# A change to a kernel

A Trainium2 kernel in raw Bass. Each change is traced through the code before it is run; then its result is given, and at the end why.

## The inputs

From the reference program:

~~~python
kernel_name = 'mk_dlrm_tower_d1_rec_r8_8f63c8'
~~~

The reference program's inputs, by name, type and shape:

~~~text
r_dense_features: float32 [2048, 128]
ids: int32 [2048, 26]
tbl_0: float32 [1250, 128]
tbl_1: float32 [1000, 128]
tbl_2: float32 [1250, 128]
tbl_3: float32 [12500, 128]
tbl_4: float32 [1250, 128]
tbl_5: float32 [1000, 128]
tbl_6: float32 [125000, 128]
tbl_7: float32 [1000, 128]
tbl_8: float32 [1250, 128]
tbl_9: float32 [1000, 128]
tbl_10: float32 [12500, 128]
tbl_11: float32 [1250, 128]
tbl_12: float32 [1250, 128]
tbl_13: float32 [1250, 128]
tbl_14: float32 [1250, 128]
tbl_15: float32 [1250, 128]
tbl_16: float32 [1250, 128]
tbl_17: float32 [1000, 128]
tbl_18: float32 [1250, 128]
tbl_19: float32 [1250, 128]
tbl_20: float32 [1000, 128]
tbl_21: float32 [1250, 128]
tbl_22: float32 [1000, 128]
tbl_23: float32 [12500, 128]
tbl_24: float32 [1000, 128]
tbl_25: float32 [1000, 128]
W_top1: float32 [607, 512]
b_top1: float32 [512]
W_top2: float32 [512, 256]
b_top2: float32 [256]
W_top3: float32 [256, 1]
~~~

## The kernel

This version passes the check below.

~~~python
from contextlib import ExitStack
import numpy as np
import concourse.bass as bass
from concourse import mybir
F32, F32R, I32 = mybir.dt.float32, mybir.dt.float32r, mybir.dt.int32
ALU = mybir.AluOpType
P = 128
BATCH, D, FEATURES = 2048, 128, 26
TILES = BATCH // P
PER_BLOCK = 2
BLOCKS = TILES // PER_BLOCK
LAST = BLOCKS - 1
COLS = PER_BLOCK * P
VECTORS = FEATURES + 1
HALF = (VECTORS - 1) // 2
PAIRS = VECTORS * HALF
H1, H2 = 512, 256
LAYER1, LAYER2 = H1 // P, H2 // P
LAYERS = LAYER1 + LAYER2 + 1
FIRST_OUTS, LAST_OUTS = range(1), range(1, LAYER1)
PRODUCT_FEATURES = [1, 5, 7, 9, 17, 20, 22, 24]
ROW_FEATURES = [f for f in range(FEATURES) if f not in PRODUCT_FEATURES]
N_ROW, N_PRODUCT = len(ROW_FEATURES), len(PRODUCT_FEATURES)
SLOT_VECTORS = [0] + [f + 1 for f in ROW_FEATURES] + [f + 1 for f in PRODUCT_FEATURES]
PRODUCT_SLOT = 1 + N_ROW
TABLE_ROWS = 1000
CHUNKS = -(-TABLE_ROWS // P)
ROWS_K = TABLE_ROWS // CHUNKS
ROWS_SPRAY = ROWS_K - ROWS_K % 16
HOT = 3
HIGH, LOW = range(2)
SPREAD = 2
SPREADS = N_PRODUCT // SPREAD
SPREAD_PLACES = 2
PART_PAIRS = [(HIGH, HIGH), (HIGH, LOW), (LOW, HIGH)]
GROUPS = [list(range(a, min(a + 4, PRODUCT_SLOT))) for a in range(0, PRODUCT_SLOT, 4)]
N_GROUPS = len(GROUPS)
EVEN_GROUPS, ODD_GROUPS = (N_GROUPS + 1) // 2, N_GROUPS // 2
IN_QUAD = 4
QUADS = P // IN_QUAD
PER_BANK = 4
FILLS = QUADS // PER_BANK
DOT_BANKS = 3
SQUARE = IN_QUAD * VECTORS
WINDOW = 32
SHARE = 2
WRAPPED = VECTORS + HALF
WRAP_SPRAY = 16
F_PER_K = P // HALF
K_PAIRS = F_PER_K * HALF
K_TILES = 1 + PAIRS // K_PAIRS
SCRATCH_STORES = 2 * IN_QUAD
HIDDEN_LOADS = K_TILES - 1
WEIGHT_LOADS = 7
AGAIN_LOADS = 4
WEIGHT_SPLITS = 3
SPLIT_AFTER = 5
def pair_rows():
    at = {}
    for a in range(VECTORS):
        for b in range(a + 1, VECTORS):
            at[a, b] = D + len(at)
    rows = []
    for f in range(VECTORS):
        for k in range(1, HALF + 1):
            pair = SLOT_VECTORS[f], SLOT_VECTORS[(f + k) % VECTORS]
            rows.append(at[min(pair), max(pair)])
    return rows
def build(nc, dense, ids, ids_by_feature, tables, W1, b1, W2, b2, W3, y):
    with ExitStack() as ctx:
        def sb(name, shape, dt=F32):
            return ctx.enter_context(nc.sbuf_tensor(name, shape, dt))
        def sb_split(name, shape):
            with nc.sbuf_tensor("whole_" + name, shape, F32) as whole:
                pass
            low = sb("low_" + name, shape, F32R)
            return whole, [sb("high_" + name, shape, F32R), low]
        def sem(name):
            return ctx.enter_context(nc.semaphore(name))
        def bank(name):
            return ctx.enter_context(nc.psum_tensor(name, [P, 512], F32))
        all_ids = sb("all_ids", [P, TILES, FEATURES], I32)
        tile_ids = sb("tile_ids", [P, PER_BLOCK, FEATURES], I32)
        spread_ids = sb("spread_ids", [P, SPREAD_PLACES, SPREAD, COLS], I32)
        rows = sb("rows", [P, PER_BLOCK, PRODUCT_SLOT, D])
        whole_tables, parts = sb_split("tables", [P, N_PRODUCT, CHUNKS, D])
        with nc.sbuf_tensor("last_weights", [P, HOT * CHUNKS * COLS], F32) as last_weights:
            pass
        one_hot = sb("one_hot", [P, HOT, CHUNKS, COLS], F32R)
        chunk_row = sb("chunk_row", [P, CHUNKS])
        identity = sb("identity", [P, P])
        combined = sb("combined", [P, PER_BLOCK, P, WINDOW])
        ahead = sb("ahead", [P, N_PRODUCT, P])
        dots = sb("dots", [P, SHARE * VECTORS, PER_BLOCK * QUADS])
        whole0, hidden0 = sb_split("hidden0", [P, K_TILES, COLS])
        whole1, hidden1 = sb_split("hidden1", [P, LAYER1, COLS])
        hidden2 = sb("hidden2", [P, LAYER2, PER_BLOCK, P])
        whole_w1, w1 = sb_split("w1", [P, K_TILES, H1])
        whole_w2, w2 = sb_split("w2", [P, LAYER1, H2])
        w3 = sb("w3", [P, LAYER2])
        bias1 = sb("bias1", [P, LAYER1])
        bias2 = sb("bias2", [P, LAYER2])
        y_sb = sb("y_sb", [P, TILES])
        w1_again = whole1[:].rearrange("p k s -> p (k s)")[:, 0:H1]
        last_w1 = last_weights[:, 0:K_TILES * H1].rearrange("p (k n) -> p k n", k=K_TILES)
        last_w1_again = last_weights[:, K_TILES * H1:(K_TILES + 1) * H1]
        last_w2 = last_weights[:, (K_TILES + 1) * H1:(K_TILES + 1) * H1 + LAYER1 * H2].rearrange("p (k n) -> p k n", k=LAYER1)
        scratch = nc.dram_tensor("scratch", (WINDOW, WRAPPED, IN_QUAD, PER_BLOCK * QUADS), F32).ap()
        turned = [bank(f"turned{i}") for i in range(2)]
        looked_up = [bank(f"looked_up{i}") for i in range(2)]
        group_bank = [turned[0], turned[1], looked_up[0], looked_up[1], turned[0]]
        dot_bank = [bank("dot_bank0"), bank("dot_bank1"), turned[1]]
        mlp_bank = [bank(f"mlp_bank{i}") for i in range(2)]
        layer1_bank = mlp_bank + looked_up
        ids_loaded = sem("ids_loaded")
        spread_loaded = [sem(f"spread_loaded{i}") for i in range(SPREAD_PLACES)]
        weights_loaded = sem("weights_loaded")
        weights_folded = sem("weights_folded")
        weights_high = sem("weights_high")
        weights_split = sem("weights_split")
        last_weights_loaded = sem("last_weights_loaded")
        last_weights_folded = sem("last_weights_folded")
        zeros_cleared = sem("zeros_cleared")
        pairs_may_split = sem("pairs_may_split")
        pairs_high = sem("pairs_high")
        pairs_split = sem("pairs_split")
        hidden1_high = sem("hidden1_high")
        hidden1_split = sem("hidden1_split")
        dense_high = sem("dense_high")
        table_loaded = [sem(f"table_loaded{n}") for n in range(N_PRODUCT)]
        high_part_made = sem("high_part_made")
        table_split = sem("table_split")
        identity_cleared = sem("identity_cleared")
        constants_ready = sem("constants_ready")
        tile_may_start = sem("tile_may_start")
        ids_copied = sem("ids_copied")
        tile_ids_ready = sem("tile_ids_ready")
        gathered = [[sem(f"gathered{u}_{g}") for g in range(N_GROUPS)] for u in range(PER_BLOCK)]
        dense_loaded = [sem(f"dense_loaded{u}") for u in range(PER_BLOCK)]
        one_hot_ready = sem("one_hot_ready")
        product_done = sem("product_done")
        product_copied = sem("product_copied")
        ahead_moved = sem("ahead_moved")
        turned_done = sem("turned_done")
        even_copied = sem("even_copied")
        odd_copied = sem("odd_copied")
        dense_kept = sem("dense_kept")
        dots_done = sem("dots_done")
        dots_copied = sem("dots_copied")
        dots_may_change = sem("dots_may_change")
        scratch_stored = sem("scratch_stored")
        hidden_loaded = [sem(f"hidden_loaded{k}") for k in range(HIDDEN_LOADS)]
        scratch_left = sem("scratch_left")
        layer_done = sem("layer_done")
        layer_copied = sem("layer_copied")
        y_stored = sem("y_stored")
        block = ctx.enter_context(nc.Block())
        TURNS = PER_BLOCK * N_GROUPS
        DOT_FILLS = PER_BLOCK * FILLS
        ids_by_tile = ids.rearrange("(p t) f -> p t f", t=TILES)
        dense_by_tile = dense.rearrange("(p t) d -> p t d", t=TILES)
        def columns(ap, only):
            if only is None:
                return ap
            return ap.rearrange("k (j u i) -> k u j i", j=IN_QUAD, u=PER_BLOCK)[:, only]
        def vectors(u):
            return combined[:, u, :, 0:VECTORS]
        def tile_columns(ap, only):
            return ap[:, 0:COLS] if only is None else ap[:, 0:P]
        @block.sync
        def _(sp):
            def load_dense(m, u):
                sp.dma_start(rows[:, u, 0:1, :],
                             dense_by_tile[:, bass.ds(m * PER_BLOCK + u, 1), :]).then_inc(dense_loaded[u], 16)
            def load_spread_ids(m, q):
                i = q % SPREAD_PLACES
                sp.dma_start(spread_ids[:, i], ids_by_feature[bass.ds(m, 1), q * SPREAD:(q + 1) * SPREAD, :].rearrange(
                    "m f s -> m (f s)").to_broadcast([P, SPREAD * COLS]).rearrange(
                    "p (f s) -> p f s", f=SPREAD)).then_inc(spread_loaded[i], 16)
            def load_table(n):
                t = tables[PRODUCT_FEATURES[n]]
                t = t.rearrange("(p c) d -> p c d", c=CHUNKS)
                for a, b in ((0, ROWS_SPRAY), (ROWS_SPRAY, ROWS_K)):
                    sp.dma_start(whole_tables[a:b, n, :, :], t[a:b]).then_inc(table_loaded[n], 16)
            def load_weights(to_w1, to_again, to_w2, loaded):
                sp.dma_start(to_w1[:, 0, :], W1[0:D, :]).then_inc(loaded, 16)
                sp.dma_start(to_again, W1[D + PAIRS:D + PAIRS + D, :]).then_inc(loaded, 16)
                sp.dma_start(to_w1[0:K_PAIRS, 1:K_TILES, :],
                             W1[D:D + PAIRS, :].rearrange("(k p) n -> p k n", p=K_PAIRS)).then_inc(loaded, 16)
                sp.dma_start(to_w2, W2.rearrange("(k p) n -> p k n", p=P)).then_inc(loaded, 16)
            def next_spread_ids(m, spreads):
                for q in spreads:
                    sp.wait_ge(one_hot_ready, m * N_PRODUCT + (q - SPREAD_PLACES + 1) * SPREAD)
                    load_spread_ids(m + q // SPREADS, q % SPREADS)
            def next_dense(m, u):
                sp.wait_ge(turned_done, m * TURNS + (u + 1) * N_GROUPS)
                load_dense(m + 1, u)
            def through_scratch(n, fills, first, only):
                s = slice(0, PER_BLOCK * QUADS) if only is None else slice(only * QUADS, (only + 1) * QUADS)
                if not first:
                    for k in range(HIDDEN_LOADS):
                        sp.wait_ge(hidden_loaded[k], n * 16)
                        sp.sem_inc(scratch_left, 1)
                sp.wait_ge(dots_copied, fills)
                for j in range(IN_QUAD):
                    c = j % SHARE * VECTORS
                    sp.dma_start(scratch[:, 1:VECTORS, j, s],
                                 dots[WINDOW * j:WINDOW * (j + 1), c + 1:c + VECTORS, s]).then_inc(scratch_stored, 16)
                    r = VECTORS - WRAP_SPRAY
                    sp.dma_start(scratch[r:VECTORS, VECTORS:WRAPPED, j, s],
                                 dots[WINDOW * j + r:WINDOW * j + VECTORS, c:c + HALF, s]).then_inc(scratch_stored, 16)
                sp.wait_ge(scratch_stored, (n + 1) * SCRATCH_STORES * 16)
                if not first:
                    sp.wait_ge(layer_done, (n - 1) * LAYERS + LAYER1)
                for k in range(HIDDEN_LOADS):
                    step = WRAPPED + 1
                    at = step * F_PER_K * k + 1
                    own = scratch.rearrange("f g j s -> (f g) j s")[at:at + step * F_PER_K, :, s]
                    if only is None:
                        own = own.rearrange("(f k) j s -> f k (j s)", k=step)[:, 0:HALF]
                        sp.dma_start(whole0[0:K_PAIRS, 1 + k, :], own).then_inc(hidden_loaded[k], 16)
                    else:
                        to = whole0[0:K_PAIRS, 1 + k, :].rearrange("p (j u i) -> p j u i", j=IN_QUAD, u=PER_BLOCK)
                        own = own.rearrange("(f k) j s -> f k j s", k=step)[:, 0:HALF]
                        sp.dma_start(to[:, :, only, :], own).then_inc(hidden_loaded[k], 16)
            sp.dma_start(all_ids[:], ids_by_tile).then_inc(ids_loaded, 16)
            load_spread_ids(0, 0)
            load_table(0)
            load_spread_ids(0, 1)
            for n in range(1, HOT):
                load_table(n)
            load_dense(0, 0)
            next_spread_ids(0, range(SPREAD_PLACES, SPREAD_PLACES + 1))
            for n in range(HOT, N_PRODUCT):
                load_table(n)
            next_spread_ids(0, range(SPREAD_PLACES + 1, SPREADS + SPREAD_PLACES))
            load_dense(0, 1)
            load_weights(whole_w1, w1_again, whole_w2[:], weights_loaded)
            with nc.allow_non_contiguous_dma(reason="a few hundred words of biases, once"):
                sp.dma_start(w3[:], W3.rearrange("(k p) o -> p (k o)", p=P)).then_inc(weights_loaded, 16)
                sp.dma_start(bias1[:], b1.rearrange("(k p) -> p k", p=P)).then_inc(weights_loaded, 16)
                sp.dma_start(bias2[:], b2.rearrange("(k p) -> p k", p=P)).then_inc(weights_loaded, 16)
            def steady(m, first):
                next_dense(m, 0)
                next_spread_ids(m + 1, range(SPREAD_PLACES, SPREADS + SPREAD_PLACES))
                next_dense(m, 1)
                through_scratch(m, (m + 1) * DOT_FILLS, first, None)
            steady(0, True)
            with sp.Fori(1, BLOCKS - 2) as m:
                steady(m, False)
            next_dense(LAST - 1, 0)
            next_spread_ids(LAST, range(SPREAD_PLACES, SPREADS))
            sp.wait_ge(product_done, BLOCKS * N_PRODUCT)
            load_weights(last_w1, last_w1_again, last_w2, last_weights_loaded)
            next_dense(LAST - 1, 1)
            through_scratch(LAST - 1, LAST * DOT_FILLS, False, None)
            through_scratch(LAST, LAST * DOT_FILLS + FILLS, False, 0)
            through_scratch(LAST + 1, BLOCKS * DOT_FILLS, False, 1)
            sp.wait_ge(layer_copied, (BLOCKS + 1) * LAYERS)
            sp.dma_start(y.rearrange("(p t) o -> p (t o)", t=TILES), y_sb[:]).then_inc(y_stored, 16)
            sp.wait_ge(y_stored, 16)
        @block.gpsimd
        def _(pool):
            def gather_tile(m, u, first):
                if not first:
                    pool.wait_ge(turned_done, (m - 1) * TURNS + (u + 1) * N_GROUPS)
                    pool.sem_inc(tile_may_start, 1)
                nc.gpsimd.tensor_copy(tile_ids[:, u, :], all_ids[:, bass.ds(m * PER_BLOCK + u, 1), :].rearrange(
                    "p t f -> p (t f)")).then_inc(ids_copied, 1)
                pool.wait_ge(ids_copied, m * PER_BLOCK + u + 1)
                pool.sem_inc(tile_ids_ready, 1)
                for g, slots in enumerate(GROUPS):
                    for slot in slots:
                        if slot == 0:
                            continue
                        f = ROW_FEATURES[slot - 1]
                        nc.gpsimd.indirect_dma_start(
                            rows[:, u, slot, :], None, tables[f][:, :],
                            bass.IndirectOffsetOnAxis(ap=tile_ids[:, u, f:f + 1], axis=0)).then_inc(gathered[u][g], 16)
            nc.gpsimd.memset(identity[:], 0.0).then_inc(identity_cleared, 1)
            nc.gpsimd.memset(combined[:, :, :, VECTORS:], 0.0).then_inc(zeros_cleared, 1)
            nc.gpsimd.iota(chunk_row[:], pattern=[[1, CHUNKS]], base=0, channel_multiplier=CHUNKS,
                           allow_small_or_imprecise_dtypes=True).then_inc(constants_ready, 1)
            pool.wait_ge(identity_cleared, 1)
            nc.gpsimd.affine_select(out=identity[:], in_=identity[:], compare_op=ALU.not_equal, fill=1.0, base=0,
                                    pattern=[[-1, P]], channel_multiplier=1).then_inc(constants_ready, 1)
            pool.wait_ge(ids_loaded, 16)
            for u in range(PER_BLOCK):
                gather_tile(0, u, True)
            with pool.Fori(1, BLOCKS) as m:
                for u in range(PER_BLOCK):
                    gather_tile(m, u, False)
        @block.tensor
        def _(pe):
            def look_up_products(m, first):
                for n in range(N_PRODUCT):
                    pe.wait_ge(one_hot_ready, m * N_PRODUCT + n + 1)
                    if first:
                        pe.wait_ge(table_split, n + 1)
                    if n >= 2:
                        pe.wait_ge(product_copied, m * N_PRODUCT + n - 1)
                    for part in (HIGH, LOW):
                        for c in range(CHUNKS):
                            last = nc.tensor.matmul(looked_up[n % 2][:, 0:COLS], parts[part][0:ROWS_K, n, c, :],
                                                    one_hot[0:ROWS_K, n % HOT, c, :],
                                                    start=(part == HIGH and c == 0),
                                                    stop=(part == LOW and c == CHUNKS - 1))
                    last.then_inc(product_done, 1)
            def turn_tile(m, u, products, first=False):
                if not first:
                    pe.wait_ge(dots_copied, (m * PER_BLOCK + u) * FILLS)
                pe.wait_ge(dense_loaded[u], (m + 1) * 16)
                for g, slots in enumerate(GROUPS):
                    if g == 2:
                        pe.wait_ge(product_copied, products)
                    pe.wait_ge(gathered[u][g], (m + 1) * 16 * (len(slots) - (g == 0)))
                    if g == 4:
                        pe.wait_ge(even_copied, (m * PER_BLOCK + u) * EVEN_GROUPS + 1)
                    for q, slot in enumerate(slots):
                        last = nc.tensor.transpose(group_bank[g][:, q * P:(q + 1) * P], rows[:, u, slot, :], identity[:])
                    last.then_inc(turned_done, 1)
            def dot_tile(m, u):
                pe.wait_ge(even_copied, (m * PER_BLOCK + u + 1) * EVEN_GROUPS)
                pe.wait_ge(odd_copied, (m * PER_BLOCK + u + 1) * ODD_GROUPS)
                if u == 0:
                    pe.wait_ge(product_copied, (m + 1) * N_PRODUCT)
                else:
                    pe.wait_ge(ahead_moved, m + 1)
                for b in range(FILLS):
                    if b >= DOT_BANKS:
                        pe.wait_ge(dots_copied, m * DOT_FILLS + u * FILLS + b - DOT_BANKS + 1)
                    for q in range(PER_BANK):
                        at = (b * PER_BANK + q) * IN_QUAD
                        last = nc.tensor.matmul(dot_bank[b % DOT_BANKS][:, q * SQUARE:(q + 1) * SQUARE],
                                                combined[:, u, at:at + IN_QUAD, :].rearrange("d j s -> d (j s)"),
                                                vectors(u)[:, at:at + IN_QUAD, :], start=True, stop=True)
                    last.then_inc(dots_done, 1)
            def layer1(n, first, outs=range(LAYER1)):
                pe.wait_ge(dense_kept, n + 1)
                pe.wait_ge(pairs_split, n + 1)
                if first:
                    pe.wait_ge(weights_split, WEIGHT_SPLITS)
                for o in outs:
                    if not first or o >= 2:
                        pe.wait_ge(layer_copied, n * LAYERS + max(0, o - 1))
                    for k in range(K_TILES):
                        rows_k = P if k == 0 else K_PAIRS
                        for w, x in PART_PAIRS:
                            last = nc.tensor.matmul(mlp_bank[o % 2][:, 0:COLS], w1[w][0:rows_k, k, o * P:(o + 1) * P],
                                                    hidden0[x][0:rows_k, k, :], start=(k == 0 and w == x),
                                                    stop=(k == K_TILES - 1 and w == LOW))
                    last.then_inc(layer_done, 1)
            def layer1_of_tile(n, only):
                pe.wait_ge(last_weights_loaded, AGAIN_LOADS * 16)
                pe.wait_ge(last_weights_folded, 1)
                pe.wait_ge(dense_kept, BLOCKS)
                pe.wait_ge(layer_copied, n * LAYERS)
                for k in range(K_TILES):
                    if k > 0:
                        pe.wait_ge(hidden_loaded[k - 1], (n + 1) * 16)
                    rows_k = P if k == 0 else K_PAIRS
                    for o in range(LAYER1):
                        last = nc.tensor.matmul(layer1_bank[o][:, 0:P].rearrange("h (j i) -> h j i", j=IN_QUAD),
                                                last_w1[0:rows_k, k, o * P:(o + 1) * P],
                                                columns(whole0[0:rows_k, k, :], only),
                                                start=(k == 0), stop=(k == K_TILES - 1))
                        if k == K_TILES - 1:
                            last.then_inc(layer_done, 1)
            def layer2(n):
                pe.wait_ge(hidden1_split, n + 1)
                for o in range(LAYER2):
                    for k in range(LAYER1):
                        for w, x in PART_PAIRS:
                            last = nc.tensor.matmul(mlp_bank[o % 2][:, 0:COLS], w2[w][:, k, o * P:(o + 1) * P],
                                                    hidden1[x][:, k, :], start=(k == 0 and w == x),
                                                    stop=(k == LAYER1 - 1 and w == LOW))
                    last.then_inc(layer_done, 1)
            def layer2_of_tile(n):
                for o in range(LAYER2):
                    for k in range(LAYER1):
                        if o == 0:
                            pe.wait_ge(layer_copied, n * LAYERS + k + 1)
                        last = nc.tensor.matmul(mlp_bank[o % 2][:, 0:P], last_w2[:, k, o * P:(o + 1) * P],
                                                whole1[:, k, 0:P], start=(k == 0), stop=(k == LAYER1 - 1))
                    last.then_inc(layer_done, 1)
            def layer3(n, only=None):
                pe.wait_ge(layer_copied, n * LAYERS + LAYER1 + LAYER2)
                for u in (range(PER_BLOCK) if only is None else [only]):
                    for k in range(LAYER2):
                        last = nc.tensor.matmul(mlp_bank[0][:, u:u + 1], hidden2[:, k, u, :], w3[:, k:k + 1],
                                                start=(k == 0), stop=(k == LAYER2 - 1))
                last.then_inc(layer_done, 1)
            pe.wait_ge(zeros_cleared, 1)
            look_up_products(0, True)
            turn_tile(0, 0, N_PRODUCT, True)
            dot_tile(0, 0)
            turn_tile(0, 1, N_PRODUCT)
            dot_tile(0, 1)
            look_up_products(1, False)
            def steady(m, first):
                turn_tile(m, 0, (m + 1) * N_PRODUCT)
                if not first:
                    layer2(m - 2)
                dot_tile(m, 0)
                if not first:
                    layer3(m - 2)
                look_up_products(m + 1, False)
                turn_tile(m, 1, (m + 2) * N_PRODUCT)
                layer1(m - 1, first, outs=FIRST_OUTS)
                dot_tile(m, 1)
                layer1(m - 1, first, outs=LAST_OUTS)
            steady(1, True)
            with pe.Fori(2, LAST) as m:
                steady(m, False)
            turn_tile(LAST, 0, BLOCKS * N_PRODUCT)
            layer2(LAST - 2)
            dot_tile(LAST, 0)
            layer3(LAST - 2)
            layer1(LAST - 1, False)
            turn_tile(LAST, 1, BLOCKS * N_PRODUCT)
            dot_tile(LAST, 1)
            layer2(LAST - 1)
            layer3(LAST - 1)
            for u in range(PER_BLOCK):
                layer1_of_tile(LAST + u, u)
                layer2_of_tile(LAST + u)
                layer3(LAST + u, u)
        def group_views(u, g):
            slots = GROUPS[g]
            n = len(slots)
            return (vectors(u)[:, :, slots[0]:slots[0] + n],
                    group_bank[g][:, 0:n * P].rearrange("d (s p) -> d p s", s=n))
        @block.scalar
        def _(act):
            def copy_products(m, features=range(N_PRODUCT)):
                for n in features:
                    act.wait_ge(product_done, m * N_PRODUCT + n + 1)
                    nc.scalar.copy(vectors(0)[:, :, PRODUCT_SLOT + n], looked_up[n % 2][:, 0:P])
                    nc.scalar.copy(ahead[:, n, :], looked_up[n % 2][:, P:COLS]).then_inc(product_copied, 1)
            def move_ahead(m, products):
                act.wait_ge(product_copied, products)
                act.sem_inc(dots_may_change, 1)
                nc.scalar.copy(vectors(1)[:, :, PRODUCT_SLOT:VECTORS],
                               ahead[:].rearrange("d n p -> d p n")).then_inc(ahead_moved, 1)
            def copy_turned(m, u):
                for g in range(1, N_GROUPS, 2):
                    act.wait_ge(turned_done, m * TURNS + u * N_GROUPS + g + 1)
                    to, of = group_views(u, g)
                    nc.scalar.copy(to, of).then_inc(odd_copied, 1)
            def copy_dots(m, u, first):
                if u == 0 and not first:
                    act.wait_ge(scratch_stored, m * SCRATCH_STORES * 16)
                    act.sem_inc(dots_may_change, 1)
                for b in range(FILLS):
                    act.wait_ge(dots_done, m * DOT_FILLS + u * FILLS + b + 1)
                    at = u * QUADS + b * PER_BANK
                    for h in range(IN_QUAD // SHARE):
                        r, c = h * SHARE * WINDOW, h * SHARE * VECTORS
                        last = nc.scalar.copy(dots[r:r + SHARE * WINDOW, :, at:at + PER_BANK],
                                              dot_bank[b % DOT_BANKS][r:r + SHARE * WINDOW, 0:PER_BANK * SQUARE].rearrange(
                                                  "p (q c) -> p c q", q=PER_BANK)[:, c:c + SHARE * VECTORS, :])
                    last.then_inc(dots_copied, 1)
            def high_pairs(n):
                for k in range(HIDDEN_LOADS):
                    act.wait_ge(hidden_loaded[k], (n + 1) * 16)
                    act.sem_inc(pairs_may_split, 1)
                nc.scalar.copy(hidden0[HIGH][0:K_PAIRS, 1:K_TILES, :], whole0[0:K_PAIRS, 1:K_TILES, :]).then_inc(pairs_high, 1)
            def high_hidden1(n):
                act.wait_ge(layer_copied, n * LAYERS + LAYER1)
                nc.scalar.copy(hidden1[HIGH][:], whole1[:]).then_inc(hidden1_high, 1)
            for n in range(N_PRODUCT):
                act.wait_ge(table_loaded[n], 32)
                nc.scalar.copy(parts[HIGH][0:ROWS_K, n, :, :], whole_tables[0:ROWS_K, n, :, :]).then_inc(high_part_made, 1)
            copy_products(0)
            move_ahead(0, N_PRODUCT)
            copy_turned(0, 0)
            copy_dots(0, 0, True)
            copy_turned(0, 1)
            copy_dots(0, 1, True)
            copy_products(1)
            move_ahead(1, 2 * N_PRODUCT)
            act.wait_ge(weights_loaded, WEIGHT_LOADS * 16)
            nc.scalar.copy(w2[HIGH][:], whole_w2[:]).then_inc(weights_high, 1)
            nc.scalar.copy(w1[HIGH][0:K_PAIRS, 1:K_TILES, :], whole_w1[0:K_PAIRS, 1:K_TILES, :]).then_inc(weights_high, 1)
            act.wait_ge(weights_folded, 1)
            nc.scalar.copy(w1[HIGH][:, 0, :], whole_w1[:, 0, :]).then_inc(weights_high, 1)
            def steady(m):
                copy_turned(m, 0)
                copy_dots(m, 0, False)
                copy_products(m + 1, range(SPLIT_AFTER))
                high_pairs(m - 1)
                copy_products(m + 1, range(SPLIT_AFTER, N_PRODUCT))
                copy_turned(m, 1)
                copy_dots(m, 1, False)
                move_ahead(m + 1, (m + 2) * N_PRODUCT)
                high_hidden1(m - 1)
            with act.Fori(1, LAST) as m:
                steady(m)
            copy_turned(LAST, 0)
            copy_dots(LAST, 0, False)
            high_pairs(LAST - 1)
            copy_turned(LAST, 1)
            copy_dots(LAST, 1, False)
            high_hidden1(LAST - 1)
        @block.vector
        def _(dve):
            def make_low_part(n):
                dve.wait_ge(table_loaded[n], 32)
                dve.wait_ge(high_part_made, n + 1)
                nc.vector.tensor_tensor(parts[LOW][0:ROWS_K, n, :, :], whole_tables[0:ROWS_K, n, :, :],
                                        parts[HIGH][0:ROWS_K, n, :, :], ALU.subtract).then_inc(table_split, 1)
            def make_one_hots(m, n, first):
                q = n // SPREAD
                i = q % SPREAD_PLACES
                if n % SPREAD == 0:
                    dve.wait_ge(spread_loaded[i], (m * (SPREADS // SPREAD_PLACES) + q // SPREAD_PLACES + 1) * 16)
                if n >= HOT:
                    dve.wait_ge(product_done, m * N_PRODUCT + n - HOT + 1)
                elif not first:
                    dve.wait_ge(product_done, m * N_PRODUCT)
                for c in range(CHUNKS):
                    last = nc.vector.tensor_scalar(one_hot[:, n % HOT, c, :], spread_ids[:, i, n % SPREAD, :],
                                                   chunk_row[:, c:c + 1], None, ALU.is_equal)
                last.then_inc(one_hot_ready, 1)
            def copy_turned(m, u, first=False):
                if u == 0 and not first:
                    dve.wait_ge(dense_kept, m)
                for g in range(0, N_GROUPS, 2):
                    dve.wait_ge(turned_done, m * TURNS + u * N_GROUPS + g + 1)
                    to, of = group_views(u, g)
                    nc.vector.tensor_copy(to, of).then_inc(even_copied, 1)
            def keep_dense(m, first):
                dve.wait_ge(even_copied, (m * PER_BLOCK + 1) * EVEN_GROUPS + 1)
                if not first:
                    dve.wait_ge(layer_done, (m - 1) * LAYERS + LAYER1)
                if m is LAST:
                    for u in range(PER_BLOCK):
                        last = nc.vector.tensor_copy(columns(whole0[:, 0, :], u),
                                                     vectors(u)[:, :, 0].rearrange("d (i j) -> d j i", j=IN_QUAD))
                    last.then_inc(dense_kept, 1)
                    return
                for u in range(PER_BLOCK):
                    nc.vector.tensor_copy(columns(hidden0[HIGH][:, 0, :], u), vectors(u)[:, :, 0].rearrange(
                        "d (i j) -> d j i", j=IN_QUAD)).then_inc(dense_high, 1)
                dve.wait_ge(dense_high, (m + 1) * PER_BLOCK)
                for u in range(PER_BLOCK):
                    last = nc.vector.tensor_tensor(columns(hidden0[LOW][:, 0, :], u),
                                                   vectors(u)[:, :, 0].rearrange("d (i j) -> d j i", j=IN_QUAD),
                                                   columns(hidden0[HIGH][:, 0, :], u), ALU.subtract)
                last.then_inc(dense_kept, 1)
            def low_pairs(n):
                dve.wait_ge(pairs_high, n + 1)
                nc.vector.tensor_tensor(hidden0[LOW][0:K_PAIRS, 1:K_TILES, :], whole0[0:K_PAIRS, 1:K_TILES, :],
                                        hidden0[HIGH][0:K_PAIRS, 1:K_TILES, :], ALU.subtract).then_inc(pairs_split, 1)
            def low_hidden1(n):
                dve.wait_ge(hidden1_high, n + 1)
                nc.vector.tensor_tensor(hidden1[LOW][:], whole1[:], hidden1[HIGH][:], ALU.subtract).then_inc(hidden1_split, 1)
            def relu_layer1(n, only=None):
                for o in range(LAYER1):
                    dve.wait_ge(layer_done, n * LAYERS + o + 1)
                    of = mlp_bank[o % 2] if only is None else layer1_bank[o]
                    nc.vector.tensor_scalar(tile_columns(whole1[:, o, :], only), tile_columns(of, only),
                                            bias1[:, o:o + 1], 0.0, ALU.add, ALU.max).then_inc(layer_copied, 1)
            def relu_layer2(n, only=None):
                for o in range(LAYER2):
                    dve.wait_ge(layer_done, n * LAYERS + LAYER1 + o + 1)
                    of = tile_columns(mlp_bank[o % 2], only)
                    to = hidden2[:, o, :, :].rearrange("h u (i j) -> h j u i", j=IN_QUAD)
                    if only is None:
                        of = of.rearrange("h (j u i) -> h j u i", j=IN_QUAD, u=PER_BLOCK)
                    else:
                        of, to = of.rearrange("h (j i) -> h j i", j=IN_QUAD), to[:, :, only, :]
                    nc.vector.tensor_scalar(to, of, bias2[:, o:o + 1], 0.0, ALU.add, ALU.max).then_inc(layer_copied, 1)
            def copy_y(n, only=None):
                dve.wait_ge(layer_done, (n + 1) * LAYERS)
                if only is None:
                    to, of = y_sb[:, bass.ds(n * PER_BLOCK, PER_BLOCK)], mlp_bank[0][:, 0:PER_BLOCK]
                else:
                    t = LAST * PER_BLOCK + only
                    to, of = y_sb[:, t:t + 1], mlp_bank[0][:, only:only + 1]
                nc.vector.tensor_copy(to, of).then_inc(layer_copied, 1)
            dve.wait_ge(constants_ready, 2)
            for n in range(N_PRODUCT):
                make_one_hots(0, n, True)
                make_low_part(n)
            copy_turned(0, 0, True)
            for n in range(HOT):
                make_one_hots(1, n, False)
            copy_turned(0, 1)
            keep_dense(0, True)
            for n in range(HOT, N_PRODUCT):
                make_one_hots(1, n, False)
            dve.wait_ge(weights_loaded, WEIGHT_LOADS * 16)
            nc.vector.tensor_tensor(whole_w1[:, 0, :], whole_w1[:, 0, :], w1_again, ALU.add).then_inc(weights_folded, 1)
            dve.wait_ge(weights_high, WEIGHT_SPLITS)
            nc.vector.tensor_tensor(w2[LOW][:], whole_w2[:], w2[HIGH][:], ALU.subtract).then_inc(weights_split, 1)
            nc.vector.tensor_tensor(w1[LOW][0:K_PAIRS, 1:K_TILES, :], whole_w1[0:K_PAIRS, 1:K_TILES, :],
                                    w1[HIGH][0:K_PAIRS, 1:K_TILES, :], ALU.subtract).then_inc(weights_split, 1)
            nc.vector.tensor_tensor(w1[LOW][:, 0, :], whole_w1[:, 0, :], w1[HIGH][:, 0, :],
                                    ALU.subtract).then_inc(weights_split, 1)
            def steady(m, first):
                copy_turned(m, 0)
                if not first:
                    relu_layer2(m - 2)
                for n in range(HOT):
                    make_one_hots(m + 1, n, False)
                if not first:
                    copy_y(m - 2)
                for n in range(HOT, N_PRODUCT):
                    make_one_hots(m + 1, n, False)
                low_pairs(m - 1)
                copy_turned(m, 1)
                relu_layer1(m - 1)
                keep_dense(m, False)
                low_hidden1(m - 1)
            steady(1, True)
            with dve.Fori(2, LAST) as m:
                steady(m, False)
            copy_turned(LAST, 0)
            relu_layer2(LAST - 2)
            copy_y(LAST - 2)
            low_pairs(LAST - 1)
            dve.wait_ge(last_weights_loaded, AGAIN_LOADS * 16)
            nc.vector.tensor_tensor(last_w1[:, 0, :], last_w1[:, 0, :], last_w1_again, ALU.add).then_inc(last_weights_folded, 1)
            relu_layer1(LAST - 1)
            copy_turned(LAST, 1)
            keep_dense(LAST, False)
            low_hidden1(LAST - 1)
            relu_layer2(LAST - 1)
            copy_y(LAST - 1)
            for u in range(PER_BLOCK):
                relu_layer1(LAST + u, u)
                relu_layer2(LAST + u, u)
                copy_y(LAST + u, u)
_INS = (['r_dense_features', 'ids'] + [f'tbl_{i}' for i in range(FEATURES)]
        + ['W_top1', 'b_top1', 'W_top2', 'b_top2', 'W_top3'])
def kernel(**inputs):
    import concourse.bacc as bacc
    from concourse.bass_utils import run_bass_kernel_spmd as run
    nc = bacc.Bacc("TRN2", target_bir_lowering=False, num_devices=1)
    order = list(range(D)) + pair_rows() + list(range(D + PAIRS, D + PAIRS + D))
    arrays, args = {}, {}
    for name in _INS:
        a = np.asarray(inputs[name])
        if name == 'W_top1':
            a = a[np.array(order)]
        a = np.ascontiguousarray(a)
        arrays["in_" + name] = a
        args[name] = nc.dram_tensor("in_" + name, a.shape, mybir.dt.from_np(a.dtype), kind="ExternalInput").ap()
    a = np.asarray(inputs['ids'])[:, PRODUCT_FEATURES].reshape(P, BLOCKS, PER_BLOCK, N_PRODUCT)
    a = np.ascontiguousarray(a.transpose(1, 3, 2, 0).reshape(BLOCKS, N_PRODUCT, COLS))
    arrays["in_ids_by_feature"] = a
    by_feature = nc.dram_tensor("in_ids_by_feature", a.shape, mybir.dt.from_np(a.dtype), kind="ExternalInput").ap()
    y = nc.dram_tensor("out_y", (BATCH, 1), F32, kind="ExternalOutput").ap()
    build(nc, args['r_dense_features'], args['ids'], by_feature, [args[f'tbl_{i}'] for i in range(FEATURES)],
          args['W_top1'], args['b_top1'], args['W_top2'], args['b_top2'], args['W_top3'], y)
    return run(nc, [arrays], core_ids=[0]).results[0]["out_y"]
~~~

## The check

Each version is built for the chip and then run in the instruction-level simulator with its race detector on. The run must end, and the outputs must be finite and agree with the reference within bounds. A version can fail by a data race, a semaphore race, a deadlock, NaN or inf, wrong values, a read of memory that it has not written, or a refusal by the build. The simulator fills memory that was never written with NaN and refuses most reads of bytes that still belong to an earlier tile.

## Change 1, to the kernel above

~~~diff
--- before.py
+++ after.py
@@ -42,10 +42,10 @@
 FILLS = QUADS // PER_BANK
 DOT_BANKS = 3
 SQUARE = IN_QUAD * VECTORS
-WINDOW = 32
-SHARE = 2
 WRAPPED = VECTORS + HALF
+SPRAY = 32
 WRAP_SPRAY = 16
+MARGIN = SPRAY - VECTORS
 F_PER_K = P // HALF
 K_PAIRS = F_PER_K * HALF
 K_TILES = 1 + PAIRS // K_PAIRS
@@ -79,8 +79,8 @@
             return ctx.enter_context(nc.semaphore(name))
         def bank(name):
             return ctx.enter_context(nc.psum_tensor(name, [P, 512], F32))
-        all_ids = sb("all_ids", [P, TILES, FEATURES], I32)
-        tile_ids = sb("tile_ids", [P, PER_BLOCK, FEATURES], I32)
+        all_ids = sb("all_ids", [P, TILES, N_ROW], I32)
+        tile_ids = sb("tile_ids", [P, PER_BLOCK, N_ROW], I32)
         spread_ids = sb("spread_ids", [P, SPREAD_PLACES, SPREAD, COLS], I32)
         rows = sb("rows", [P, PER_BLOCK, PRODUCT_SLOT, D])
         whole_tables, parts = sb_split("tables", [P, N_PRODUCT, CHUNKS, D])
@@ -89,12 +89,25 @@
         one_hot = sb("one_hot", [P, HOT, CHUNKS, COLS], F32R)
         chunk_row = sb("chunk_row", [P, CHUNKS])
         identity = sb("identity", [P, P])
-        combined = sb("combined", [P, PER_BLOCK, P, WINDOW])
+        combined = sb("combined", [P, PER_BLOCK, P, VECTORS])
+        with nc.sbuf_tensor("high_hidden1", [P, LAYER1, COLS], F32R) as high_hidden1:
+            pass
         ahead = sb("ahead", [P, N_PRODUCT, P])
-        dots = sb("dots", [P, SHARE * VECTORS, PER_BLOCK * QUADS])
-        whole0, hidden0 = sb_split("hidden0", [P, K_TILES, COLS])
-        whole1, hidden1 = sb_split("hidden1", [P, LAYER1, COLS])
-        hidden2 = sb("hidden2", [P, LAYER2, PER_BLOCK, P])
+        dots = sb("dots", [P, SQUARE, PER_BLOCK * QUADS])
+        with nc.sbuf_tensor("whole_hidden0", [P, K_TILES, COLS], F32) as whole0:
+            pass
+        low_hidden0 = sb("low_hidden0", [P, K_TILES, COLS], F32R)
+        high_dense = sb("high_dense", [P, COLS], F32R)
+        with nc.sbuf_tensor("hidden2", [P, LAYER2, PER_BLOCK, P], F32) as hidden2:
+            pass
+        high_pairs = sb("high_pairs", [P, HIDDEN_LOADS, COLS], F32R)
+        def hidden0(part, rows_k, k):
+            if part == LOW:
+                return low_hidden0[0:rows_k, k, :]
+            return high_dense[:] if k == 0 else high_pairs[0:rows_k, k - 1, :]
+        with nc.sbuf_tensor("whole_hidden1", [P, LAYER1, COLS], F32) as whole1:
+            pass
+        hidden1 = [high_hidden1, sb("low_hidden1", [P, LAYER1, COLS], F32R)]
         whole_w1, w1 = sb_split("w1", [P, K_TILES, H1])
         whole_w2, w2 = sb_split("w2", [P, LAYER1, H2])
         w3 = sb("w3", [P, LAYER2])
@@ -105,7 +118,7 @@
         last_w1 = last_weights[:, 0:K_TILES * H1].rearrange("p (k n) -> p k n", k=K_TILES)
         last_w1_again = last_weights[:, K_TILES * H1:(K_TILES + 1) * H1]
         last_w2 = last_weights[:, (K_TILES + 1) * H1:(K_TILES + 1) * H1 + LAYER1 * H2].rearrange("p (k n) -> p k n", k=LAYER1)
-        scratch = nc.dram_tensor("scratch", (WINDOW, WRAPPED, IN_QUAD, PER_BLOCK * QUADS), F32).ap()
+        scratch = nc.dram_tensor("scratch", (MARGIN + SPRAY, WRAPPED, IN_QUAD, PER_BLOCK * QUADS), F32).ap()
         turned = [bank(f"turned{i}") for i in range(2)]
         looked_up = [bank(f"looked_up{i}") for i in range(2)]
         group_bank = [turned[0], turned[1], looked_up[0], looked_up[1], turned[0]]
@@ -120,10 +133,10 @@
         weights_split = sem("weights_split")
         last_weights_loaded = sem("last_weights_loaded")
         last_weights_folded = sem("last_weights_folded")
-        zeros_cleared = sem("zeros_cleared")
         pairs_may_split = sem("pairs_may_split")
         pairs_high = sem("pairs_high")
         pairs_split = sem("pairs_split")
+        hidden1_may_split = sem("hidden1_may_split")
         hidden1_high = sem("hidden1_high")
         hidden1_split = sem("hidden1_split")
         dense_high = sem("dense_high")
@@ -163,8 +176,6 @@
             if only is None:
                 return ap
             return ap.rearrange("k (j u i) -> k u j i", j=IN_QUAD, u=PER_BLOCK)[:, only]
-        def vectors(u):
-            return combined[:, u, :, 0:VECTORS]
         def tile_columns(ap, only):
             return ap[:, 0:COLS] if only is None else ap[:, 0:P]
         @block.sync
@@ -203,18 +214,19 @@
                         sp.sem_inc(scratch_left, 1)
                 sp.wait_ge(dots_copied, fills)
                 for j in range(IN_QUAD):
-                    c = j % SHARE * VECTORS
-                    sp.dma_start(scratch[:, 1:VECTORS, j, s],
-                                 dots[WINDOW * j:WINDOW * (j + 1), c + 1:c + VECTORS, s]).then_inc(scratch_stored, 16)
-                    r = VECTORS - WRAP_SPRAY
-                    sp.dma_start(scratch[r:VECTORS, VECTORS:WRAPPED, j, s],
-                                 dots[WINDOW * j + r:WINDOW * j + VECTORS, c:c + HALF, s]).then_inc(scratch_stored, 16)
+                    before = MARGIN if j == IN_QUAD - 1 else 0
+                    a, r, c = VECTORS * j - before, MARGIN - before, VECTORS * j
+                    sp.dma_start(scratch[r:r + SPRAY, 1:VECTORS, j, s],
+                                 dots[a:a + SPRAY, c + 1:c + VECTORS, s]).then_inc(scratch_stored, 16)
+                    a, r = VECTORS * (j + 1) - WRAP_SPRAY, MARGIN + VECTORS - WRAP_SPRAY
+                    sp.dma_start(scratch[r:r + WRAP_SPRAY, VECTORS:WRAPPED, j, s],
+                                 dots[a:a + WRAP_SPRAY, c:c + HALF, s]).then_inc(scratch_stored, 16)
                 sp.wait_ge(scratch_stored, (n + 1) * SCRATCH_STORES * 16)
                 if not first:
                     sp.wait_ge(layer_done, (n - 1) * LAYERS + LAYER1)
                 for k in range(HIDDEN_LOADS):
                     step = WRAPPED + 1
-                    at = step * F_PER_K * k + 1
+                    at = MARGIN * WRAPPED + step * F_PER_K * k + 1
                     own = scratch.rearrange("f g j s -> (f g) j s")[at:at + step * F_PER_K, :, s]
                     if only is None:
                         own = own.rearrange("(f k) j s -> f k (j s)", k=step)[:, 0:HALF]
@@ -276,9 +288,8 @@
                         f = ROW_FEATURES[slot - 1]
                         nc.gpsimd.indirect_dma_start(
                             rows[:, u, slot, :], None, tables[f][:, :],
-                            bass.IndirectOffsetOnAxis(ap=tile_ids[:, u, f:f + 1], axis=0)).then_inc(gathered[u][g], 16)
+                            bass.IndirectOffsetOnAxis(ap=tile_ids[:, u, slot - 1:slot], axis=0)).then_inc(gathered[u][g], 16)
             nc.gpsimd.memset(identity[:], 0.0).then_inc(identity_cleared, 1)
-            nc.gpsimd.memset(combined[:, :, :, VECTORS:], 0.0).then_inc(zeros_cleared, 1)
             nc.gpsimd.iota(chunk_row[:], pattern=[[1, CHUNKS]], base=0, channel_multiplier=CHUNKS,
                            allow_small_or_imprecise_dtypes=True).then_inc(constants_ready, 1)
             pool.wait_ge(identity_cleared, 1)
@@ -331,9 +342,9 @@
                         pe.wait_ge(dots_copied, m * DOT_FILLS + u * FILLS + b - DOT_BANKS + 1)
                     for q in range(PER_BANK):
                         at = (b * PER_BANK + q) * IN_QUAD
-                        last = nc.tensor.matmul(dot_bank[b % DOT_BANKS][:, q * SQUARE:(q + 1) * SQUARE],
-                                                combined[:, u, at:at + IN_QUAD, :].rearrange("d j s -> d (j s)"),
-                                                vectors(u)[:, at:at + IN_QUAD, :], start=True, stop=True)
+                        quad = combined[:, u, at:at + IN_QUAD, :].rearrange("d j s -> d (j s)")
+                        last = nc.tensor.matmul(dot_bank[b % DOT_BANKS][0:SQUARE, q * SQUARE:(q + 1) * SQUARE], quad, quad,
+                                                start=True, stop=True)
                     last.then_inc(dots_done, 1)
             def layer1(n, first, outs=range(LAYER1)):
                 pe.wait_ge(dense_kept, n + 1)
@@ -347,7 +358,7 @@
                         rows_k = P if k == 0 else K_PAIRS
                         for w, x in PART_PAIRS:
                             last = nc.tensor.matmul(mlp_bank[o % 2][:, 0:COLS], w1[w][0:rows_k, k, o * P:(o + 1) * P],
-                                                    hidden0[x][0:rows_k, k, :], start=(k == 0 and w == x),
+                                                    hidden0(x, rows_k, k), start=(k == 0 and w == x),
                                                     stop=(k == K_TILES - 1 and w == LOW))
                     last.then_inc(layer_done, 1)
             def layer1_of_tile(n, only):
@@ -390,7 +401,6 @@
                         last = nc.tensor.matmul(mlp_bank[0][:, u:u + 1], hidden2[:, k, u, :], w3[:, k:k + 1],
                                                 start=(k == 0), stop=(k == LAYER2 - 1))
                 last.then_inc(layer_done, 1)
-            pe.wait_ge(zeros_cleared, 1)
             look_up_products(0, True)
             turn_tile(0, 0, N_PRODUCT, True)
             dot_tile(0, 0)
@@ -428,19 +438,19 @@
         def group_views(u, g):
             slots = GROUPS[g]
             n = len(slots)
-            return (vectors(u)[:, :, slots[0]:slots[0] + n],
+            return (combined[:, u, :, slots[0]:slots[0] + n],
                     group_bank[g][:, 0:n * P].rearrange("d (s p) -> d p s", s=n))
         @block.scalar
         def _(act):
             def copy_products(m, features=range(N_PRODUCT)):
                 for n in features:
                     act.wait_ge(product_done, m * N_PRODUCT + n + 1)
-                    nc.scalar.copy(vectors(0)[:, :, PRODUCT_SLOT + n], looked_up[n % 2][:, 0:P])
+                    nc.scalar.copy(combined[:, 0, :, PRODUCT_SLOT + n], looked_up[n % 2][:, 0:P])
                     nc.scalar.copy(ahead[:, n, :], looked_up[n % 2][:, P:COLS]).then_inc(product_copied, 1)
             def move_ahead(m, products):
                 act.wait_ge(product_copied, products)
                 act.sem_inc(dots_may_change, 1)
-                nc.scalar.copy(vectors(1)[:, :, PRODUCT_SLOT:VECTORS],
+                nc.scalar.copy(combined[:, 1, :, PRODUCT_SLOT:VECTORS],
                                ahead[:].rearrange("d n p -> d p n")).then_inc(ahead_moved, 1)
             def copy_turned(m, u):
                 for g in range(1, N_GROUPS, 2):
@@ -454,18 +464,17 @@
                 for b in range(FILLS):
                     act.wait_ge(dots_done, m * DOT_FILLS + u * FILLS + b + 1)
                     at = u * QUADS + b * PER_BANK
-                    for h in range(IN_QUAD // SHARE):
-                        r, c = h * SHARE * WINDOW, h * SHARE * VECTORS
-                        last = nc.scalar.copy(dots[r:r + SHARE * WINDOW, :, at:at + PER_BANK],
-                                              dot_bank[b % DOT_BANKS][r:r + SHARE * WINDOW, 0:PER_BANK * SQUARE].rearrange(
-                                                  "p (q c) -> p c q", q=PER_BANK)[:, c:c + SHARE * VECTORS, :])
-                    last.then_inc(dots_copied, 1)
-            def high_pairs(n):
+                    nc.scalar.copy(dots[0:SQUARE, :, at:at + PER_BANK],
+                                   dot_bank[b % DOT_BANKS][0:SQUARE, 0:PER_BANK * SQUARE].rearrange(
+                                       "p (q c) -> p c q", q=PER_BANK)).then_inc(dots_copied, 1)
+            def split_pairs(n):
                 for k in range(HIDDEN_LOADS):
                     act.wait_ge(hidden_loaded[k], (n + 1) * 16)
                     act.sem_inc(pairs_may_split, 1)
-                nc.scalar.copy(hidden0[HIGH][0:K_PAIRS, 1:K_TILES, :], whole0[0:K_PAIRS, 1:K_TILES, :]).then_inc(pairs_high, 1)
-            def high_hidden1(n):
+                nc.scalar.copy(high_pairs[0:K_PAIRS], whole0[0:K_PAIRS, 1:K_TILES, :]).then_inc(pairs_high, 1)
+            def split_hidden1(n, moved):
+                act.wait_ge(ahead_moved, moved)
+                act.sem_inc(hidden1_may_split, 1)
                 act.wait_ge(layer_copied, n * LAYERS + LAYER1)
                 nc.scalar.copy(hidden1[HIGH][:], whole1[:]).then_inc(hidden1_high, 1)
             for n in range(N_PRODUCT):
@@ -488,20 +497,22 @@
                 copy_turned(m, 0)
                 copy_dots(m, 0, False)
                 copy_products(m + 1, range(SPLIT_AFTER))
-                high_pairs(m - 1)
+                split_pairs(m - 1)
                 copy_products(m + 1, range(SPLIT_AFTER, N_PRODUCT))
                 copy_turned(m, 1)
                 copy_dots(m, 1, False)
                 move_ahead(m + 1, (m + 2) * N_PRODUCT)
-                high_hidden1(m - 1)
+                split_hidden1(m - 1, m + 2)
             with act.Fori(1, LAST) as m:
                 steady(m)
             copy_turned(LAST, 0)
             copy_dots(LAST, 0, False)
-            high_pairs(LAST - 1)
+            act.wait_ge(layer_done, (LAST - 1) * LAYERS)
+            act.sem_inc(pairs_may_split, 1)
+            split_pairs(LAST - 1)
             copy_turned(LAST, 1)
             copy_dots(LAST, 1, False)
-            high_hidden1(LAST - 1)
+            split_hidden1(LAST - 1, BLOCKS)
         @block.vector
         def _(dve):
             def make_low_part(n):
@@ -536,22 +547,22 @@
                 if m is LAST:
                     for u in range(PER_BLOCK):
                         last = nc.vector.tensor_copy(columns(whole0[:, 0, :], u),
-                                                     vectors(u)[:, :, 0].rearrange("d (i j) -> d j i", j=IN_QUAD))
+                                                     combined[:, u, :, 0].rearrange("d (i j) -> d j i", j=IN_QUAD))
                     last.then_inc(dense_kept, 1)
                     return
                 for u in range(PER_BLOCK):
-                    nc.vector.tensor_copy(columns(hidden0[HIGH][:, 0, :], u), vectors(u)[:, :, 0].rearrange(
+                    nc.vector.tensor_copy(columns(high_dense[:], u), combined[:, u, :, 0].rearrange(
                         "d (i j) -> d j i", j=IN_QUAD)).then_inc(dense_high, 1)
                 dve.wait_ge(dense_high, (m + 1) * PER_BLOCK)
                 for u in range(PER_BLOCK):
-                    last = nc.vector.tensor_tensor(columns(hidden0[LOW][:, 0, :], u),
-                                                   vectors(u)[:, :, 0].rearrange("d (i j) -> d j i", j=IN_QUAD),
-                                                   columns(hidden0[HIGH][:, 0, :], u), ALU.subtract)
+                    last = nc.vector.tensor_tensor(columns(low_hidden0[:, 0, :], u),
+                                                   combined[:, u, :, 0].rearrange("d (i j) -> d j i", j=IN_QUAD),
+                                                   columns(high_dense[:], u), ALU.subtract)
                 last.then_inc(dense_kept, 1)
             def low_pairs(n):
                 dve.wait_ge(pairs_high, n + 1)
-                nc.vector.tensor_tensor(hidden0[LOW][0:K_PAIRS, 1:K_TILES, :], whole0[0:K_PAIRS, 1:K_TILES, :],
-                                        hidden0[HIGH][0:K_PAIRS, 1:K_TILES, :], ALU.subtract).then_inc(pairs_split, 1)
+                nc.vector.tensor_tensor(low_hidden0[0:K_PAIRS, 1:K_TILES, :], whole0[0:K_PAIRS, 1:K_TILES, :],
+                                        high_pairs[0:K_PAIRS], ALU.subtract).then_inc(pairs_split, 1)
             def low_hidden1(n):
                 dve.wait_ge(hidden1_high, n + 1)
                 nc.vector.tensor_tensor(hidden1[LOW][:], whole1[:], hidden1[HIGH][:], ALU.subtract).then_inc(hidden1_split, 1)
@@ -644,6 +655,8 @@
         a = np.asarray(inputs[name])
         if name == 'W_top1':
             a = a[np.array(order)]
+        if name == 'ids':
+            a = a[:, ROW_FEATURES]
         a = np.ascontiguousarray(a)
         arrays["in_" + name] = a
         args[name] = nc.dram_tensor("in_" + name, a.shape, mybir.dt.from_np(a.dtype), kind="ExternalInput").ap()
~~~

### Trace

1. The diff in order.
 - Constants: `WINDOW` and `SHARE` go; `SPRAY = 32` and `MARGIN = SPRAY - VECTORS` = 5 come.
 - `all_ids` and `tile_ids` narrow from 26 to 18 columns; `combined` from 32 to 27; `dots` grows from 54 to 108 columns.
 - `high_hidden1` is allocated and released before `ahead`, so it shares its bytes. `whole0` shares `low_hidden0`; `hidden2` shares the start of `high_pairs`; `whole1` shares `low_hidden1`. `high_dense` is separate.
 - `scratch` has 37 rows. `zeros_cleared`, its memset and PE wait go; `hidden1_may_split` comes.
 - Scratch stores and loads get new offsets; the gather index becomes `slot - 1`.
 - The dot matmul uses one 108-column operand twice; its copy becomes one instruction.
 - `split_pairs`, `split_hidden1` and a wait on `layer_done` at LAST are new.
 - The host selects `ROW_FEATURES` columns of `ids`.

2. Names. Does anything still use `WINDOW`, `SHARE`, `vectors(` or the old `hidden0[...]`? The former uses in the allocations, `dot_tile`, `group_views`, `copy_products`, `move_ahead`, `copy_dots`, ACT's `high_pairs`, `keep_dense`, `layer1`, `low_pairs` and the scratch stores are all rewritten. The ACT functions `high_pairs` and `high_hidden1` are renamed, so the tensor names are not shadowed.

3. Space, in bytes per partition. 1152 + 144 + 4096 + 19456 (`rows`) = 24848. Tables 65536 gives 90384; `one_hot` 24576 gives 114960; `chunk_row` and `identity` 544 give 115504. `combined` 27648 gives 143152; `ahead` 4096 gives 147248; `dots` 27648 gives 174896. `low_hidden0` 4096, `high_dense` 1024, `high_pairs` 3072 and `low_hidden1` 4096 give 187184. `w1` 16384 and `w2` 8192 give 211760; the small ones (96) give 211856. The Trainium skill's SBUF page puts the usable space at about 208 KiB, so about 1,000 bytes remain. Padding of a few small tensors costs about 100. The released tensors are no larger than what is then placed over them. It fits, narrowly.

4. Dot matmul. `quad` is [128, 4*27 = 108], contiguous because the row step is now 27. Output is [108, 108], in columns q*108 up to 432 of 512. Each of four groups is start and stop at once, so the clearing of bank bits harms nothing, as the PSUM page states that only bits are cleared. Rows 108 to 127 are not written; the copy reads `[0:SQUARE, 0:432]` as [108, 108, 4] into `dots[0:SQUARE, :, at:at+4]`. Shapes agree, and no padding column remains for which the removed memset was needed.

5. Did the removed `pe.wait_ge(zeros_cleared, 1)` also guard `identity`? PE first waits `one_hot_ready`, which DVE raises after `dve.wait_ge(constants_ready, 2)`, covering both the iota and the affine_select. That chain remains.

6. Scratch stores. j=0: `before`=0, a=0, r=5: dots rows 0..31 to scratch 5..36; the own rows 0..26 land at 5..31. j=1: a=27, rows 27..58. j=2: a=54, rows 54..85. j=3: `before`=5, a=76, r=0: rows 76..107 to scratch 0..31, so 81..107 land at 5..31. Highest partition is 107, which the copy writes. Columns c+1..c+26 go to g 1..26, the diagonal block of j.
 Wrap: a=27j+11, r=16: vectors 11..26 to scratch 16..31, g 27..39, from columns c..c+12. Stores of one j touch disjoint g; different j differ in the third index.

7. Scratch loads. Vector f, distance kk+1 sits at (f+5)*40 + f+1+kk = 200 + 41f + 1 + kk. `at` = 200 + 369k + 1 matches. For k=2 the slice ends at 939+369 = 1308 of 1480. Is every element read written? For f up to 13, g is at most 26; for f from 14, g up to 39 lies in rows 11..26 of the wrap. All are covered. Store count per trip is still 8.

8. Does `high_pairs` overwrite `hidden2` while it is read? In trip m, DVE `relu_layer2(m-2)` writes `hidden2` and PE `layer3(m-2)` reads it, followed on PE by `look_up_products(m+1)`. ACT `split_pairs(m-1)` comes after `copy_products(m+1, range(SPLIT_AFTER))`, whose fifth wait is product_done (m+1)*8+5. The TensorE page states that matmuls complete in program order, so `layer3(m-2)` has finished; it had itself waited for the DVE write. m=1 has no `hidden2` use yet.

9. The other direction: `relu_layer2(m-2)` over `high_pairs` of m-2. Its readers are DVE `low_pairs(m-2)` (through `pairs_split`, PE) and PE `layer1(m-2)`, ended in trip m-1. `relu_layer2` waits for layer_done of `layer2(m-2)`, later in PE order. Ordered.

10. LAST has no product lookup to order it. `act.wait_ge(layer_done, (LAST - 1) * LAYERS)` asks for 42 = the count after `layer3(5)`; `layer1(6)` increments only afterwards. Could this hang? PE reaches `layer3(5)` after `dot_tile(LAST, 0)`, which needs `copy_dots(LAST, 0)`, already ahead of this wait on ACT, and DVE's `relu_layer2(5)`, ahead of `low_pairs(6)`. It advances. Later `relu_layer2(6)` waits on `layer2(6)`, after `layer1(6)` in PE order; the single-tile layers do not read `high_pairs`.

11. `high_hidden1` over `ahead`. In trip m, `move_ahead(m+1)` raises ahead_moved to m+2; `split_hidden1(m - 1, m + 2)` waits for exactly that, then writes. Trip 1 gives 3: one each from blocks 0, 1, 2. The last call asks BLOCKS = 8, the number raised by `move_ahead(0..7)`.
 When is `ahead` written next? `copy_products(m+2)` in trip m+1 waits product_done (m+2)*8+1, after `layer2(m-1)` on PE, which reads the high part and waited `hidden1_split`, so DVE's read is over too. After block 7 there is no further product. The cycle question: `layer2(m-1)` needs ACT's end of trip m, which needs only PE's trip m. No cycle.

12. `whole0` with `low_hidden0`, and `whole1` with `low_hidden1`, keep the earlier overlap of whole and low; `low_pairs` subtracts in place elementwise. `w1_again` still lies in `whole1`, read by the fold before the first `relu_layer1`. `high_dense` is rewritten by `keep_dense` after `layer_done` of `layer1(m-1)`. `hidden0(x, rows_k, k)` returns [128,256] or [117,256], equal to the weight rows.

13. ids. Host columns follow `ROW_FEATURES`; slot s uses feature `ROW_FEATURES[s-1]`, column s-1. `in_ids_by_feature` is built from the unsliced input. Consistent.

14. Weighing: no fault found. The riskiest new access is the ACT write of `high_pairs` over `hidden2`, closed by product_done in the loop and by the `layer_done` wait at LAST. What doubt remains is the space margin of about 1 KiB. A pass is forecast.

Verdict before the run: it passes the check (chance of passing: 86 in 100).

### Result

The version passed the check.

## Why change 1 passed

A near version failed with a data race:

~~~text
RaceCondition: Single-core race (core 0)
WRITE(high_pairs) without proper synchronization with prior op READ(hidden2) which is PE instruction #2242, but this WRITE is only synchronized with PE instructions through #2241.
Prior Instruction I-1882 :  PE Matmult wait:S[layer_copied]>=41 out=[dt.float32@mlp_bank0_set:[[512, 128], [1, 1]]] in=[dt.float32@w3_set:[[2, 128], [1, 1]], dt.float32@hidden2_set:[[512, 128], [1, 128]]] start_tensor_calc=True stop_tensor_calc=False tile_size=(128, 128) tile_position=(0, 0) 
[cut]
~~~

From that version to this one:

~~~diff
--- before.py
+++ after.py
@@ -508,4 +508,6 @@
             copy_turned(LAST, 0)
             copy_dots(LAST, 0, False)
+            act.wait_ge(layer_done, (LAST - 1) * LAYERS)
+            act.sem_inc(pairs_may_split, 1)
             split_pairs(LAST - 1)
             copy_turned(LAST, 1)
~~~

`hidden2` is allocated and released just before `high_pairs`, so the two share bytes, and ACT's copy into `high_pairs` must follow PE's last read of `hidden2`. Inside the loop, `split_pairs(m-1)` comes after `copy_products(m+1, range(SPLIT_AFTER))`. Its `product_done` waits are met only by lookups that PE issues after `layer3(m-2)`, and the TensorE page says that matmuls complete in program order.

At LAST no lookup remains. `copy_dots(LAST, 0, False)` orders ACT only after `dot_tile(LAST, 0)`, which PE runs before `layer3(LAST - 2)`. The `hidden_loaded` chain reaches back only to `layer_done` 39.

The added `act.wait_ge(layer_done, (LAST - 1) * LAYERS)` asks for 6*7 = 42, the count raised by the last matmul of `layer3(5)`.

The near version lacks this wait. Its message names WRITE(high_pairs) against READ(hidden2) by a PE matmul with `layer_copied>=41`, that is 5*7+6, the first matmul of `layer3(5)`. The write is ordered only through PE #2241, likely the last matmul of `dot_tile(7, 0)`, one short of #2242. The rule, from the message, is that an overlay's write must be ordered after the other name's last read; the overlay itself is in the code.

On a chip. No chip run of this version is shown, and a pass in the simulator leaves that open.

The trace in hindsight. The forecast was right. Step 10 decided it: it saw that LAST has no lookup to order the write and that 42 falls after `layer3(5)`; step 8 closed the loop trips.

Step 11 has one false phrase, "which needs only PE's trip m": the end of ACT's trip m also needs `layer_copied` from DVE's `relu_layer1(m-1)` and `hidden_loaded` from SP's loads. Neither waits for `layer2(m-1)`, so the conclusion holds.

Step 3 recounts to 211856 bytes, with about 1,000 left of about 208 KiB; its padding of "about 100" is a guess. The pass settles that the layout fits the build, and that the `ahead` and `high_pairs` overlays raise no race in the simulator.

To carry over. When two SBUF names are laid over the same bytes, check the ordering wait for the code after the loop separately, since the work that ordered the accesses inside the loop may be absent there.
